# Assignment of the three PSUM matmul buffers to the 70 units of a round, and where the rotation makes up for 70 not being a multiple of three

A Trainium2 kernel in raw Bass, reviewed for correctness before it was run.

## The reference

~~~python
import numpy as np
import jax
import jax.numpy as jnp
def _softmax(x, axis=-1):
    return jax.nn.softmax(x, axis=axis)
def _gelu(x):
    return jax.nn.gelu(x, approximate=True)
def _silu(x):
    return jax.nn.silu(x)
def _sigmoid(x):
    return jax.nn.sigmoid(x)
def _layernorm(x, axis=-1, eps=1e-05):
    m = jnp.mean(x, axis=axis, keepdims=True)
    v = jnp.var(x, axis=axis, keepdims=True)
    return (x - m) / jnp.sqrt(v + eps)
def _scatter_add(tgt, idx, src, axis=0):
    return tgt.at[idx].add(src)
def _segment_sum(src, seg, n):
    return jax.ops.segment_sum(src, seg, n)
kernel_name = 'mk_rec_standalone_d1_rec_r8_53cfa7'
def setup_inputs(seed: int=0):
    np.random.seed(seed)
    _w = jnp.asarray
    def _rec_inputs():
        import jax
        import jax.numpy as jnp
        _rk = jax.random.key(seed)
        r_x = -0.000392918 + 0.999932 * jax.random.normal(jax.random.fold_in(_rk, 1), (2048, 32, 64), jnp.float32)
        return r_x
    r_x = _rec_inputs()
    def _L0_rec_setup():
        import jax, jax.numpy as jnp
        import numpy as np
        BATCH = 1024
        NUM_FIELDS = 32
        EMBED_DIM = 64
        NUM_IX = NUM_FIELDS * (NUM_FIELDS - 1) // 2
        key = jax.random.key(seed)
        kx, kk = jax.random.split(key)
        x = jax.random.normal(kx, (BATCH, NUM_FIELDS, EMBED_DIM), dtype=jnp.float32)
        fan = EMBED_DIM + EMBED_DIM
        limit = float(np.sqrt(6.0 / fan))
        kernel = jax.random.uniform(kk, (EMBED_DIM, NUM_IX, EMBED_DIM), dtype=jnp.float32, minval=-limit, maxval=limit)
        return {'x': x, 'kernel': kernel}
    _L0_rec_all = _L0_rec_setup()
    _L0_rec_in = {k: v for k, v in _L0_rec_all.items() if k in ('kernel',)}
    del _L0_rec_all
    return {'r_x': r_x, 'L0_rec_kernel': _L0_rec_in['kernel']}
def reference(r_x, L0_rec_kernel):
    import jax
    import jax.numpy as jnp
    def _L0_rec_ref(x, kernel):
        import jax, jax.numpy as jnp
        import numpy as np
        BATCH = 1024
        NUM_FIELDS = 32
        EMBED_DIM = 64
        NUM_IX = NUM_FIELDS * (NUM_FIELDS - 1) // 2
        num_fields = x.shape[1]
        row, col = np.triu_indices(num_fields, k=1)
        p = x[:, row]
        q = x[:, col]
        out = jnp.einsum('bni,oni,bno->bn', p, kernel, q)
        return out
    y = _L0_rec_ref(r_x, L0_rec_kernel)
    return y
_drawn_inputs = setup_inputs
def setup_inputs(seed=0):
    import zlib
    import numpy as np
    out = dict(_drawn_inputs(seed))
    spreads = {}
    factors = {}
    for name, (base, spread) in spreads.items():
        noise = np.random.default_rng([zlib.crc32(name.encode()), seed]).standard_normal(out[name].shape)
        drawn = base * np.exp(spread * noise) if base else spread * noise
        out[name] = jnp.asarray(drawn.astype(out[name].dtype))
    for name, factor in factors.items():
        out[name] = (out[name] * factor).astype(out[name].dtype)
    return out
~~~

## The kernel before

This version passed the check below.

~~~python
from contextlib import ExitStack
import concourse.bass as bass
from concourse import mybir
BATCH = 2048
FIELDS = 32
E = 64
PAIRS = FIELDS * (FIELDS - 1) // 2
NAT = 4
XT = (FIELDS - NAT) // 2
ROUNDS = XT // 2
SINGLE = XT - 1
TILES = 2 * SINGLE + 1
PLACES = SINGLE
CH = 512
CHUNKS = BATCH // CH
HB = BATCH // 2
BT = BATCH // 128
RW = NAT * E
PIECES = 4
PB = BT // PIECES
CORNER = NAT - 1
BLK = 4 * 128
KRING = 3
TBUF, PBUF = 3, 7
GROUP = SINGLE + 1
SUM_LAG = 2
ROW_LAG = 4
def steps(rows_after, tiles):
    out = []
    for t in tiles:
        out.append(("tile", t))
        out += [("row", r) for r, after in rows_after.items() if t in after]
    return out
EVEN_STEPS = steps({0: (0, 1, 3, 4), 1: (6, 7, 9, 10)}, range(0, SINGLE + 1))
ODD_STEPS = steps({2: (15, 16, 18, 19), 3: (21, 22, 23, 24)}, range(SINGLE + 1, TILES))
UNITS = []
for kind, n in EVEN_STEPS + ODD_STEPS:
    if kind == "tile":
        UNITS += [("tile", n, 0), ("tile", n, 1)]
    else:
        UNITS.append(("row", n, sum(u[:2] == ("row", n) for u in UNITS)))
NU = len(UNITS)
ROW_UNITS = [l for l, u in enumerate(UNITS) if u[0] == "row"]
CORNER_UNITS = CORNER * PIECES
T_OF = [l % TBUF for l in range(NU)]
if NU % TBUF == 1:
    T_OF[-1] = 1
P_OF = [l % PBUF for l in range(NU)]
SLOTS = [("row", 0), ("row", 0), 0, 1, 2, 3, 4, 5, ("row", 1), ("row", 1), 6, 7, 8, 9, 10, 11,
         12, SINGLE, SINGLE, 14, ("row", 2), ("row", 2), 15, 16, 17, 18, 19, 20,
         ("row", 3), ("row", 3), 21, 22, 23, 24, 25, 26]
BLOCKS = len(SLOTS) // 4
def slot_of(tile):
    return SLOTS.index(tile)
def last_unit_of_block(b):
    readers = SLOTS[4 * b:4 * b + 4]
    return max(l for l, u in enumerate(UNITS) if (u[:2] if u[0] == "row" else u[1]) in readers)
def last_unit_of_tile(tile):
    return UNITS.index(("tile", tile, 1))
def user_before(l, buffers):
    for back, units in ((0, range(l - 1, -1, -1)), (1, range(NU - 1, l, -1))):
        for m in units:
            if buffers[m] == buffers[l]:
                return back, m
def second_row(place, j):
    most = j if isinstance(j, int) else ROUNDS - 2
    return 0 if place + most < PLACES else (j + (place + 16 - PLACES)) // 16
def build(nc, x, xn, w, wc, out, out_rows):
    f32, f32r = mybir.dt.float32, mybir.dt.float32r
    ALU, ACT, AX = mybir.AluOpType, mybir.ActivationFunctionType, mybir.AxisListType
    ctx = ExitStack()
    with ctx:
        def sb(name, shape, dt=f32):
            return ctx.enter_context(nc.sbuf_tensor(name, shape, dt))
        def sem(name):
            return ctx.enter_context(nc.semaphore(name))
        xs = sb("xs", [128, XT + 2, BATCH])
        xnat = xs[:, XT:XT + 2, :].rearrange("p a b -> p (a b)").rearrange("p (t n) -> p t n", n=RW)
        stack = sb("stack", [128, 4 * BATCH], f32r)
        kraw = sb("kraw", [128, BLK])
        khi = sb("khi", [128, KRING, BLK], f32r)
        klo = sb("klo", [128, KRING, BLK], f32r)
        prod = sb("prod", [128, PBUF, HB])
        sums = sb("sums", [128, CH])
        row_sums = sb("row_sums", [128, 2, BT, 2, NAT])
        ones = sb("ones", [128, 64])
        tps = ctx.enter_context(nc.psum_tensor("tps", [128, TBUF, HB], f32))
        rps = ctx.enter_context(nc.psum_tensor("rps", [128, 2, CH], f32))
        first_x = list(range(ROUNDS - 1, XT))
        rest_x = list(range(ROUNDS - 2, -1, -1))
        corner_loaded = [sem("corner_a_half_loaded"), sem("corner_a_loaded"), sem("corner_b_loaded")]
        xnat_loaded = sem("xnat_loaded")
        x_loaded = {k: sem(f"x_loaded_{k}") for k in first_x}
        x_rest_loaded = sem("x_rest_loaded")
        kraw_loaded = sem("kraw_loaded")
        ones_zeroed = sem("ones_zeroed")
        ones_ready = sem("ones_ready")
        khi_ready = sem("khi_ready")
        klo_ready = sem("klo_ready")
        xtmp_ready = sem("xtmp_ready")
        xhi_ready = sem("xhi_ready")
        xlo_ready = sem("xlo_ready")
        t_ready = sem("t_ready")
        prod_ready = sem("prod_ready")
        tile_summed = sem("tile_summed")
        halves_added = sem("halves_added")
        row_sums_zeroed = sem("row_sums_zeroed")
        row_reduced = sem("row_reduced")
        sums_copied = sem("sums_copied")
        sums_stored = sem("sums_stored")
        rows_stored = [sem("even_rows_stored"), sem("odd_rows_stored")]
        def units_before(i):
            return NU * i + CORNER_UNITS
        def blocks_before(i):
            return BLOCKS * i + CORNER
        def halves_before(i):
            return 8 * i + 2 * CORNER
        def pieces_before(i):
            return 4 * PIECES * i + CORNER_UNITS
        def row_of(engine, i):
            return ROUNDS - 1 - i if isinstance(i, int) else engine.snap(i * -1 + (ROUNDS - 1))
        block = ctx.enter_context(nc.Block())
        @block.sync
        def _(sp):
            def load_corner(n):
                if n:
                    sp.wait_ge(klo_ready, n)
                for top in (0, E):
                    sp.dma_start(kraw[top:top + E, :RW], wc[n]).then_inc(kraw_loaded, 16)
            def load_block(i, b):
                sp.wait_ge(klo_ready, blocks_before(i) + b)
                for top in (0, E):
                    sp.dma_start(kraw[top:top + E, :], w[i, b]).then_inc(kraw_loaded, 16)
            def load_x(k):
                sp.dma_start(xs[:, k, :], x[k]).then_inc(x_loaded[k], 16)
            load_corner(0)
            sp.dma_start(xs[:, 0, :HB], x[XT, :, :HB]).then_inc(corner_loaded[0], 16)
            sp.dma_start(xs[:, 0, HB:], x[XT, :, HB:]).then_inc(corner_loaded[1], 16)
            load_corner(1)
            sp.dma_start(xs[0:E, 1, :], x[XT + 1, 0:E, :]).then_inc(corner_loaded[2], 16)
            load_corner(2)
            sp.dma_start(xnat, xn).then_inc(xnat_loaded, 16)
            for k in first_x[:2]:
                load_x(k)
            for b in range(BLOCKS):
                load_block(0, b)
                if b < 3:
                    for k in first_x[2 + 2 * b:4 + 2 * b]:
                        load_x(k)
                elif b < 6:
                    sp.wait_ge(xlo_ready, halves_before(0))
                    for k in rest_x[2 * (b - 3):2 * (b - 2)]:
                        sp.dma_start(xs[:, k, :], x[k]).then_inc(x_rest_loaded, 16)
            with sp.Fori(1, ROUNDS) as i:
                for b in range(BLOCKS):
                    load_block(i, b)
        @block.scalar
        def _(act):
            def split_half(k, odd, slot, h):
                src = slice(E * odd, E * odd + E)
                dst = slice(E * (1 - odd), E * (1 - odd) + E)
                at = slot * BATCH + h * HB
                source = xs[src, k, h * HB:(h + 1) * HB]
                nc.scalar.activation(stack[src, at:at + HB], source, ACT.Copy).then_inc(xtmp_ready, 1)
                nc.scalar.activation(stack[dst, at:at + HB], source, ACT.Copy).then_inc(xhi_ready, 1)
            def even_half(i, j, n, h, first):
                if h == 0:
                    if first:
                        act.wait_ge(t_ready, PIECES if n == 0 else CORNER_UNITS)
                        act.wait_ge(x_loaded[ROUNDS + i if n else j], 16)
                    else:
                        act.wait_ge(t_ready, units_before(i - 1) + last_unit_of_tile(SINGLE - 1 + n) + 1)
                split_half(ROUNDS + i if n else j, 0, n, h)
            def odd_half(i, j, n, h):
                if h == 0:
                    act.wait_ge(t_ready, units_before(i))
                split_half(ROUNDS + i if n else j, 1, 2 + n, h)
            def weights(i, b, back=0):
                n = b % KRING
                act.wait_ge(kraw_loaded, 32 * (blocks_before(i) + b + 1))
                if back == "corner":
                    act.wait_ge(t_ready, (b + 1) * PIECES)
                else:
                    act.wait_ge(t_ready, units_before(i - back) + last_unit_of_block((b - KRING) % BLOCKS) + 1)
                nc.scalar.activation(khi[:, n, :], kraw[:, :], ACT.Copy).then_inc(khi_ready, 1)
            def store_rows(i, odd):
                act.wait_ge(row_reduced, pieces_before(i) + 2 * PIECES * (odd + 1))
                act.dma_start(out_rows[i, odd], row_sums[:, odd]).then_inc(rows_stored[odd], 16)
            def store_sums(i, odd, first):
                act.wait_ge(tile_summed, TILES * i + (TILES if odd else GROUP))
                if not first or odd:
                    act.wait_ge(sums_stored, 16 * (2 * i + odd))
                nc.scalar.activation(sums[:, :], rps[:, odd, :], ACT.Copy).then_inc(sums_copied, 1)
                act.wait_ge(sums_copied, 2 * i + odd + 1)
                act.dma_start(out[2 * i + odd], sums[:, :]).then_inc(sums_stored, 16)
            def corner():
                for n in range(CORNER):
                    act.wait_ge(kraw_loaded, 32 * (n + 1))
                    nc.scalar.activation(khi[:, n, :RW], kraw[:, :RW], ACT.Copy).then_inc(khi_ready, 1)
                    for h in range(2):
                        act.wait_ge(corner_loaded[2 if n == 2 else max(n, h)], 16)
                        split_half(n // 2, n % 2, (0, 2, 1)[n], h)
            def even_part(i, j, first):
                weights(i, 2, "corner" if first else 1)
                odd_half(i, j, 0, 0)
                if not first:
                    store_sums(i - 1, 1, False)
                    store_rows(i - 1, 1)
                weights(i, 3)
                odd_half(i, j, 0, 1)
                weights(i, 4)
                odd_half(i, j, 1, 0)
                odd_half(i, j, 1, 1)
                weights(i, 5)
            def odd_part(i, following, j, last, first=False):
                weights(i, 6)
                if not last:
                    even_half(following, j, 0, 0, False)
                store_sums(i, 0, first)
                store_rows(i, 0)
                if not last:
                    even_half(following, j, 0, 1, False)
                weights(i, 7)
                if not last:
                    even_half(following, j, 1, 0, False)
                weights(i, 8)
                if not last:
                    even_half(following, j, 1, 1, False)
                    weights(following, 0, 1)
                    weights(following, 1, 1)
            corner()
            for h in range(2):
                even_half(0, ROUNDS - 1, 0, h, True)
                weights(0, h, "corner")
            for h in range(2):
                even_half(0, ROUNDS - 1, 1, h, True)
            act.wait_ge(row_reduced, CORNER_UNITS)
            for odd in range(2):
                act.dma_start(out_rows[ROUNDS, odd], row_sums[:, odd]).then_inc(rows_stored[odd], 16)
            even_part(0, ROUNDS - 1, True)
            act.wait_ge(x_rest_loaded, 16 * len(rest_x))
            odd_part(0, 1, ROUNDS - 2, False, True)
            even_part(1, ROUNDS - 2, False)
            with act.Fori(2, ROUNDS) as i:
                j = row_of(act, i)
                odd_part(i - 1, i, j, False)
                even_part(i, j, False)
            odd_part(ROUNDS - 1, ROUNDS, None, True)
            store_sums(ROUNDS - 1, 1, False)
            store_rows(ROUNDS - 1, 1)
            act.wait_ge(sums_stored, 16 * 2 * ROUNDS)
            for odd in range(2):
                act.wait_ge(rows_stored[odd], 16 * (ROUNDS + 1))
        @block.gpsimd
        def _(pool):
            nc.gpsimd.memset(row_sums[:, :, :, :, :], 0.0).then_inc(row_sums_zeroed, 1)
            nc.gpsimd.memset(ones[:, :], 0.0).then_inc(ones_zeroed, 1)
            pool.wait_ge(ones_zeroed, 1)
            nc.gpsimd.memset(ones[0:E, 32:33], 1.0).then_inc(ones_ready, 1)
            nc.gpsimd.memset(ones[E:2 * E, 33:34], 1.0).then_inc(ones_ready, 1)
            pool.wait_ge(ones_ready, 2)
            pool.wait_ge(row_sums_zeroed, 1)
            def low_half(k, odd, slot, h, nth):
                src = slice(E * odd, E * odd + E)
                at = slot * BATCH + h * HB
                pool.wait_ge(xtmp_ready, nth)
                nc.gpsimd.tensor_tensor(stack[src, at:at + HB], xs[src, k, h * HB:(h + 1) * HB],
                                        stack[src, at:at + HB].bitcast(f32), ALU.subtract).then_inc(xlo_ready, 1)
            def even_half(i, j, n, h):
                low_half(ROUNDS + i if n else j, 0, n, h, halves_before(i) + 2 * n + h + 1)
            def odd_half(i, j, n, h, blocks, pieces):
                pool.wait_ge(klo_ready, blocks)
                if not (isinstance(pieces, int) and pieces == 0):
                    pool.wait_ge(halves_added, 2 * pieces)
                low_half(ROUNDS + i if n else j, 1, 2 + n, h, halves_before(i) + 4 + 2 * n + h + 1)
                pool.wait_ge(xlo_ready, halves_before(i) + 4 + 2 * n + h + 1)
            def weights(i, b, cols=BLK, nth=None):
                n = b % KRING
                pool.wait_ge(khi_ready, blocks_before(i) + b + 1 if nth is None else nth)
                nc.gpsimd.tensor_tensor(klo[:, n, :cols], kraw[:, :cols], khi[:, n, :cols].bitcast(f32),
                                        ALU.subtract).then_inc(klo_ready, 1)
            def piece(i, n):
                l = ROW_UNITS[n]
                v = prod[:, P_OF[l], :].rearrange("p (n o) -> p n o", o=E)
                pool.wait_ge(prod_ready, units_before(i) + l + 1)
                for m, width in enumerate((E // 2, E // 4)):
                    if m:
                        pool.wait_ge(halves_added, 2 * (4 * PIECES * i + n) + 1)
                    nc.gpsimd.tensor_tensor(v[:, :, 0:width], v[:, :, 0:width], v[:, :, width:2 * width],
                                            ALU.add).then_inc(halves_added, 1)
            def even_part(i, j):
                blocks, pieces = blocks_before(i), 4 * PIECES * i
                weights(i, 2)
                piece(i, 0)
                piece(i, 1)
                odd_half(i, j, 0, 0, blocks + 3, pieces + 2)
                piece(i, 2)
                piece(i, 3)
                weights(i, 3)
                odd_half(i, j, 0, 1, blocks + 4, pieces + 4)
                piece(i, 4)
                weights(i, 4)
                piece(i, 5)
                odd_half(i, j, 1, 0, blocks + 5, pieces + 6)
                piece(i, 6)
                piece(i, 7)
                odd_half(i, j, 1, 1, blocks + 5, pieces + 8)
                weights(i, 5)
            def odd_part(i, following, j, last):
                weights(i, 6)
                if not last:
                    even_half(following, j, 0, 0)
                piece(i, 8)
                piece(i, 9)
                if not last:
                    even_half(following, j, 0, 1)
                piece(i, 10)
                weights(i, 7)
                piece(i, 11)
                if not last:
                    even_half(following, j, 1, 0)
                weights(i, 8)
                piece(i, 12)
                piece(i, 13)
                if not last:
                    even_half(following, j, 1, 1)
                    weights(following, 0)
                piece(i, 14)
                piece(i, 15)
                if not last:
                    weights(following, 1)
            for n in range(CORNER):
                weights(0, n, RW, n + 1)
            pool.wait_ge(xlo_ready, halves_before(0))
            even_half(0, ROUNDS - 1, 0, 0)
            weights(0, 0)
            even_half(0, ROUNDS - 1, 0, 1)
            weights(0, 1)
            even_half(0, ROUNDS - 1, 1, 0)
            even_half(0, ROUNDS - 1, 1, 1)
            even_part(0, ROUNDS - 1)
            with pool.Fori(1, ROUNDS) as i:
                j = row_of(pool, i)
                odd_part(i - 1, i, j, False)
                even_part(i, j)
            odd_part(ROUNDS - 1, ROUNDS, None, True)
        @block.tensor
        def _(pe):
            def x_parts(odd, place, j, c):
                at = 2 * odd * BATCH + c * CH + second_row(place, j) * BATCH
                return stack[:, at:at + CH] if isinstance(at, int) else stack[:, bass.ds(at, CH)]
            def tile_half(j, tile, h, buf):
                if tile == SINGLE:
                    terms = [(slot_of(tile), lambda c: stack[:, 2 * BATCH + c * CH:2 * BATCH + (c + 1) * CH]),
                             (slot_of(tile) + 1, lambda c: stack[:, BATCH + c * CH:BATCH + (c + 1) * CH])]
                else:
                    odd = int(tile > SINGLE)
                    terms = [(slot_of(tile), lambda c: x_parts(odd, tile - (SINGLE + 1) * odd, j, c))]
                passes = [(part, slot, x_of) for slot, x_of in terms for part in (khi, klo)]
                for m, (part, slot, x_of) in enumerate(passes):
                    at = slot % 4 * 128
                    for c in range(2):
                        last = nc.tensor.matmul(tps[:, buf, c * CH:(c + 1) * CH],
                                                part[:, slot // 4 % KRING, at:at + 128], x_of(2 * h + c),
                                                start=m == 0, stop=m == len(passes) - 1)
                return last
            def row_piece(stack_slot, ring, piece, buf, skip=0):
                for t in range(PB):
                    first = stack_slot * BATCH + (piece * PB + t) * 128
                    for part in (khi, klo):
                        last = nc.tensor.matmul(tps[:, buf, t * RW + skip * E:(t + 1) * RW],
                                                stack[:, first:first + 128], part[:, ring, skip * E:RW],
                                                start=part is khi, stop=part is klo)
                return last
            def unit(i, j, l, first):
                kind, n, h = UNITS[l]
                back, user = user_before(l, T_OF)
                pe.wait_ge(prod_ready, units_before(i) if first and back else units_before(i - back) + user + 1)
                slot = slot_of(n) if kind == "tile" else SLOTS.index(("row", n))
                if h == 0:
                    last_slot = slot + (n == SINGLE and kind == "tile")
                    pe.wait_ge(klo_ready, blocks_before(i) + last_slot // 4 + 1)
                half = h if kind == "tile" else h * 2 // PIECES
                need = None
                if kind == "row":
                    need = n
                elif n in (0, SINGLE, SINGLE + 1):
                    need = {0: 0, SINGLE: 2, SINGLE + 1: 2}[n]
                elif (n - (SINGLE + 1) * (n > SINGLE)) + ROUNDS - 1 >= PLACES:
                    need = 1 + 2 * (n > SINGLE)
                if need is not None:
                    pe.wait_ge(xhi_ready, halves_before(i) + 2 * need + half + 1)
                    pe.wait_ge(xlo_ready, halves_before(i) + 2 * need + half + 1)
                if kind == "tile":
                    last = tile_half(j, n, h, T_OF[l])
                else:
                    last = row_piece(n, slot // 4 % KRING, h, T_OF[l])
                last.then_inc(t_ready, 1)
            def sum_tile(i, tile, first):
                odd = int(tile > SINGLE)
                place = tile - GROUP * odd
                if place == 0 and not first:
                    pe.wait_ge(sums_copied, 2 * i - 1 + odd)
                l = last_unit_of_tile(tile)
                pe.wait_ge(prod_ready, units_before(i) + l + 1)
                for c in range(CHUNKS):
                    last = nc.tensor.matmul(rps[32 * c:32 * c + 32, odd, :],
                                            ones[:, 32 - 2 * place:64 - 2 * place],
                                            prod[:, P_OF[l - 1 + c // 2], c % 2 * CH:(c % 2 + 1) * CH],
                                            start=place == 0, stop=place == GROUP - 1 - odd)
                last.then_inc(tile_summed, 1)
            def sums_due(i, l, first):
                for tile in range(TILES):
                    second = tile
                    if last_unit_of_tile(second) + SUM_LAG == l:
                        sum_tile(i, tile, first)
            def round_(i, j, first):
                for l in range(NU):
                    unit(i, j, l, first)
                    if not first:
                        sums_due(i - 1, l + NU, False)
                    sums_due(i, l, first)
            for n in range(CORNER_UNITS):
                row, piece = n // PIECES, n % PIECES
                if n >= TBUF:
                    pe.wait_ge(prod_ready, n - TBUF + 1)
                pe.wait_ge(klo_ready, row + 1)
                pe.wait_ge(xhi_ready, 2 * row + piece * 2 // PIECES + 1)
                pe.wait_ge(xlo_ready, 2 * row + piece * 2 // PIECES + 1)
                row_piece((0, 2, 1)[row], row, piece, n % TBUF, row + 1).then_inc(t_ready, 1)
            pe.wait_ge(ones_ready, 2)
            round_(0, ROUNDS - 1, True)
            with pe.Fori(1, ROUNDS) as i:
                j = row_of(pe, i)
                round_(i, j, False)
            sum_tile(ROUNDS - 1, TILES - 1, False)
        @block.vector
        def _(dve):
            def reduce_row(buf, half, place, piece, terms, skip=0):
                v = prod[:, buf, :].rearrange("p (t c o) -> p t c o", c=NAT, o=E)[:, :, skip:, 0:terms]
                nc.vector.tensor_reduce(row_sums[:, half, piece * PB:(piece + 1) * PB, place, skip:], v,
                                        AX.X, ALU.add).then_inc(row_reduced, 1)
            def multiply_row(piece, tbuf, pbuf, skip=0):
                def of(a):
                    return a.rearrange("p (t n) -> p t n", n=RW)[:, :, skip * E:]
                nc.vector.tensor_tensor(of(prod[:, pbuf, :]), of(tps[:, tbuf, :]),
                                        xnat[:, piece * PB:(piece + 1) * PB, skip * E:],
                                        ALU.mult).then_inc(prod_ready, 1)
            def multiply_half(i, j, tile, h, tbuf, pbuf):
                b = slice(h * HB, (h + 1) * HB)
                if tile == SINGLE:
                    for rows, k in ((slice(0, E), j), (slice(E, 2 * E), ROUNDS + i)):
                        last = nc.vector.tensor_tensor(prod[rows, pbuf, :], tps[rows, tbuf, :],
                                                       xs[rows, k, b], ALU.mult)
                else:
                    place = tile if tile < SINGLE else tile - SINGLE - 1
                    second = second_row(place, j)
                    k = j + (place + 1) if isinstance(second, int) and not second else \
                        (j * (second * -1 + 1) + (place + 1)) % (XT + 2)
                    last = nc.vector.tensor_tensor(prod[:, pbuf, :], tps[:, tbuf, :], xs[:, k, b], ALU.mult)
                last.then_inc(prod_ready, 1)
            def unit(i, j, l, first):
                kind, n, h = UNITS[l]
                back, user = user_before(l, P_OF)
                if not (first and back):
                    if UNITS[user][0] == "tile":
                        dve.wait_ge(tile_summed, TILES * (i - back) + UNITS[user][1] + 1)
                    else:
                        dve.wait_ge(row_reduced, pieces_before(i - back) + ROW_UNITS.index(user) + 1)
                dve.wait_ge(t_ready, units_before(i) + l + 1)
                if kind == "tile":
                    multiply_half(i, j, n, h, T_OF[l], P_OF[l])
                else:
                    multiply_row(h, T_OF[l], P_OF[l])
            def reduce_due(i, l):
                due = l - ROW_LAG
                if due in ROW_UNITS:
                    _, row, piece = UNITS[due]
                    n = ROW_UNITS.index(due)
                    if n in (0, 2 * PIECES):
                        dve.wait_ge(rows_stored[row // 2], 16 * (i + 1))
                    dve.wait_ge(halves_added, 2 * (4 * PIECES * i + n + 1))
                    reduce_row(P_OF[due], row // 2, row % 2, piece, E // 4)
            def round_(i, j, first):
                for l in range(NU):
                    reduce_due(i, l)
                    if first and UNITS[l][0] == "tile" and UNITS[l][2] == 0 and UNITS[l][1] + 1 < len(first_x):
                        dve.wait_ge(x_loaded[first_x[UNITS[l][1] + 1]], 16)
                    unit(i, j, l, first)
            for n in range(CORNER):
                src = slice(E * (n % 2), E * (n % 2) + E)
                for h in range(2):
                    at = (0, 2, 1)[n] * BATCH + h * HB
                    dve.wait_ge(xtmp_ready, 2 * n + h + 1)
                    nc.vector.tensor_tensor(stack[src, at:at + HB], xs[src, n // 2, h * HB:(h + 1) * HB],
                                            stack[src, at:at + HB].bitcast(f32), ALU.subtract)\
                        .then_inc(xlo_ready, 1)
            dve.wait_ge(xnat_loaded, 16)
            dve.wait_ge(row_sums_zeroed, 1)
            for n in range(CORNER_UNITS + 1):
                if n < CORNER_UNITS:
                    if n >= PBUF:
                        dve.wait_ge(row_reduced, n - PBUF + 1)
                    dve.wait_ge(t_ready, n + 1)
                    multiply_row(n % PIECES, n % TBUF, n % PBUF, n // PIECES + 1)
                if n:
                    row, piece = (n - 1) // PIECES, (n - 1) % PIECES
                    dve.wait_ge(prod_ready, n)
                    reduce_row((n - 1) % PBUF, row // 2, row % 2, piece, E, row + 1)
            dve.wait_ge(row_reduced, CORNER_UNITS)
            dve.wait_ge(x_loaded[first_x[0]], 16)
            round_(0, ROUNDS - 1, True)
            dve.wait_ge(x_rest_loaded, 16 * len(rest_x))
            with dve.Fori(1, ROUNDS) as i:
                j = row_of(dve, i)
                round_(i, j, False)
def tiles_of_round(i):
    j = ROUNDS - 1 - i
    even = [(2 * j, k) for k in range(j + 1, XT)] + [(2 * (XT - 1 - j), k) for k in range(XT - j, XT)]
    return even, [(r + 1, k) for r, k in even]
def rows_of_round(i):
    j = ROUNDS - 1 - i
    return 2 * j, 2 * (XT - 1 - j), 2 * j + 1, 2 * (XT - 1 - j) + 1
def pair_number(r, c):
    return r * FIELDS - r * (r + 1) // 2 + c - r - 1
def kernel(r_x, L0_rec_kernel):
    import numpy as np
    import concourse.bacc as bacc
    from concourse.bass_utils import run_bass_kernel_spmd
    x = np.asarray(r_x)
    wk = np.asarray(L0_rec_kernel)
    xt = np.ascontiguousarray(x.transpose(1, 2, 0)).reshape(FIELDS // 2, 2 * E, BATCH)
    xn = np.ascontiguousarray(x[:, FIELDS - NAT:].reshape(BT, 128, RW).transpose(1, 0, 2))
    by_in = wk.transpose(2, 1, 0)
    by_out = wk.transpose(0, 1, 2)
    wt = np.zeros((ROUNDS, E, 4 * BLOCKS, 2, E), wk.dtype)
    wc = np.zeros((CORNER, E, NAT, E), wk.dtype)
    order = np.zeros((2 * ROUNDS, 16, 2), np.int64) - 1
    row_order = np.zeros((ROUNDS + 1, 2, 2, NAT), np.int64) - 1
    last_fields = range(FIELDS - NAT, FIELDS)
    for i in range(ROUNDS):
        j = ROUNDS - 1 - i
        for odd, tiles in enumerate(tiles_of_round(i)):
            for s, (r, k) in enumerate(tiles):
                for m in range(2):
                    n = pair_number(r, 2 * k + m)
                    wt[i, :, slot_of(s + (SINGLE + 1) * odd), m] = by_in[:, n]
                    order[2 * i + odd, s, m] = n
        top = pair_number(2 * j, 2 * j + 1)
        low = pair_number(2 * (XT - 1 - j), 2 * (XT - 1 - j) + 1)
        wt[i, :, slot_of(SINGLE), 0] = by_out[:, top]
        wt[i, :, slot_of(SINGLE) + 1, 1] = by_in[:, low]
        order[2 * i, SINGLE] = top, low
        for row, r in enumerate(rows_of_round(i)):
            for m, c in enumerate(last_fields):
                n = pair_number(r, c)
                wt[i, :, SLOTS.index(("row", row)) + m // 2, m % 2] = by_in[:, n]
                row_order[i, row // 2, row % 2, m] = n
    for row in range(CORNER):
        for m in range(row + 1, NAT):
            n = pair_number(FIELDS - NAT + row, FIELDS - NAT + m)
            wc[row, :, m] = by_in[:, n]
            row_order[ROUNDS, row // 2, row % 2, m] = n
    wt = np.ascontiguousarray(wt.reshape(ROUNDS, E, BLOCKS, BLK).transpose(0, 2, 1, 3))
    wc = wc.reshape(CORNER, E, RW)
    f32 = mybir.dt.float32
    nc = bacc.Bacc("TRN2", target_bir_lowering=False, num_devices=1)
    arrays = {"x_t": xt, "x_nat": xn, "w_t": wt, "w_corner": wc}
    args = [nc.dram_tensor(name, a.shape, f32, kind="ExternalInput").ap() for name, a in arrays.items()]
    args += [nc.dram_tensor("sums_t", (2 * ROUNDS, 128, CH), f32, kind="ExternalOutput").ap(),
             nc.dram_tensor("row_sums_t", (ROUNDS + 1, 2, 128, BT, 2, NAT), f32, kind="ExternalOutput").ap()]
    build(nc, *args)
    got = run_bass_kernel_spmd(nc, [arrays], core_ids=[0]).results[0]
    tiles = np.asarray(got["sums_t"]).reshape(2 * ROUNDS, CHUNKS, 32, CH).transpose(1, 3, 0, 2).reshape(BATCH, -1)
    rows = np.asarray(got["row_sums_t"]).transpose(3, 2, 0, 1, 4, 5).reshape(BATCH, -1)
    result = np.empty((BATCH, PAIRS), x.dtype)
    for source, where in ((tiles, order.reshape(-1)), (rows, row_order.reshape(-1))):
        result[:, where[where >= 0]] = source[:, where >= 0]
    return result
~~~

## The change

A round has 70 units and three PSUM buffers, so a plain rotation would give the last unit of one round and the first of the next the same buffer. The earlier version handled this by giving the last unit another buffer, which made the reuse tight at the round boundary. This version moves the irregular step to the first half of the single tile, at the turn from even to odd rows. The odd half then rotates in step, the round ends on buffer 2, and the next begins on buffer 0.

~~~diff
--- before.py
+++ after.py
@@ -41,11 +41,11 @@
         UNITS.append(("row", n, sum(u[:2] == ("row", n) for u in UNITS)))
 NU = len(UNITS)
 ROW_UNITS = [l for l, u in enumerate(UNITS) if u[0] == "row"]
 CORNER_UNITS = CORNER * PIECES
-T_OF = [l % TBUF for l in range(NU)]
-if NU % TBUF == 1:
-    T_OF[-1] = 1
+assert NU % TBUF == 1
+TURN = UNITS.index(("tile", SINGLE, 0))
+T_OF = [l % TBUF if l < TURN else (l - 2) % TBUF if l == TURN else (l - 1) % TBUF for l in range(NU)]
 P_OF = [l % PBUF for l in range(NU)]
 SLOTS = [("row", 0), ("row", 0), 0, 1, 2, 3, 4, 5, ("row", 1), ("row", 1), 6, 7, 8, 9, 10, 11,
          12, SINGLE, SINGLE, 14, ("row", 2), ("row", 2), 15, 16, 17, 18, 19, 20,
          ("row", 3), ("row", 3), 21, 22, 23, 24, 25, 26]
~~~

## The check

The check is the build for the chip, then a run in the instruction-level simulator with its race detector on. The run must end, and the outputs must be finite and agree with the reference within bounds. The ways it can end:

A. it passes
B. a data race: two accesses to the same memory (SBUF, PSUM or DRAM) that nothing orders, a PSUM bank conflict among them
C. a semaphore race: a wait that different increments can meet, or an increment or clear that is not ordered with a wait and can change what the wait sees
D. deadlock or hang: instructions wait on each other for ever, whether the build finds the cycle, the simulator stops, or the run times out
E. NaN or inf turns up in an output or on the way
F. wrong values: finite, but they differ from the reference by more than the check allows
G. a read of memory that was never written or still holds another tile's data, or an access out of bounds
H. the build refuses the kernel: no space, an operand or instruction that the hardware rules do not allow, or a check of the builder such as low-precision accumulation
I. the chip stops the program with an error

## The review, before the run

**Numbers.** Even steps give 14·2 + 8 = 36 units and odd steps 13·2 + 8 = 34, so `NU` = 70. `assert NU % TBUF == 1` holds. Tile 13 is the last even step, so `TURN` = 34. `T_OF` for units 31 to 38 is 1, 2, 0, 2, 1, 2, 0, 1. Units 67, 68, 69 take 0, 1, 2, and the next round starts 0, 1, 2. No two consecutive units share a buffer.

**Reuse of `tps` (the changed part).** PE writes `tps[:, T_OF[l]]` and DVE reads it. The order comes from `pe.wait_ge(prod_ready, ...)`, whose value is derived from `user_before(l, T_OF)`.
- Unit 34, buffer 2: previous user 32, so it waits for unit 32's product.
- Unit 35, buffer 1: previous user 31. This value is lower than the one before and already met.
- Unit 36, buffer 2: previous user 34. Unit 37, buffer 0: 33. Unit 38, buffer 1: 35.
- Units 0, 1, 2 of a later round: 67, 68, 69 with `back` = 1.
- Round 0: units 0, 1, 2 have `first and back`, and wait for all 12 corner products.

DVE indexes with the same `T_OF[l]` after `dve.wait_ge(t_ready, units_before(i) + l + 1)`. No buffer number or lag is hard-coded elsewhere.

**Single tile.** Unit 34 is read by two DVE instructions, and only the second increments `prod_ready`. DVE runs them in order. The old unit 37 already relied on this same increment to reuse unit 34's buffer, so unit 36 needs nothing new.

**PSUM banks.** `tps` is 3 × 4 KiB and `rps` 2 × 2 KiB, all 16 KiB. Each unit buffer is two whole banks. The Trainium skill's "PSUM — Partial Sum Buffer" page forbids two engines on one bank and quadrant at once. PE on buffer 2 (unit 36) overlaps at most DVE on buffer 1 (unit 35). Start flags stay inside a unit.

**Deadlock, the least trusted place.** Units 34 and 36 now wait only two units back.
- PE 34 needs DVE 32. DVE 32 needs the sum of tile 9 (issued after unit 27) and the reduce of row unit 26 (at DVE step 30). That reduce needs Pool piece 6, which needs product 26 and the preceding `odd_half(i, j, 1, 0, ...)`. The Act half behind that follows `weights(i, 4)`, which needs `t_ready` only to unit 15.
- PE 36 needs DVE 34. DVE 34 follows the reduce of unit 29, hence Pool piece 7 and product 29. Its product slot belonged to unit 27, whose tile 10 is summed after unit 30.
- `sum_tile` for tile 12 runs after unit 35 and needs product 33. Tile 13 runs after unit 37 and needs product 35. Both units are already issued.
- At the boundary, unit 0 waits for 67 and unit 1 for 68. DVE 67 follows the reduce of unit 62, so it needs Pool piece 14. That piece follows `weights(following, 0)`, whose Act side waits for unit 53. No cycle appears.

**Semaphore counts.** Each unit still raises `t_ready` and `prod_ready` once. Totals stay 12 + 70·i. `prod_ready` has only DVE as producer.

**Implied ordering.** Unit 1 no longer waits for product 69, but `sum_tile` for tile 26 waits for it itself. Stack and weight reuse are guarded by `t_ready`, `klo_ready` and `xlo_ready`, not by the PSUM rotation. `P_OF` is unchanged, with 70 divisible by 7.

**Shapes, values, uninitialised reads.** Operands, slices and arithmetic are unchanged. A unit fills its whole `tps` buffer before DVE reads it. The skipped corner columns are not read.

Chances: A 94%, B 2%, C 0.5%, D 2%, E 0.2%, F 0.7%, G 0.3%, H 0.2%, I 0.1%.

Forecast: A

## The result

The version passed the check.

## An earlier try

An earlier version of this change deadlocked:

~~~text
DeadlockException: Deadlock detected!
simulate(): machine quiescent with 6 timeline(s) still parked — deadlock:
  core 0 I-1968: parked on SemWait { wait: SyncWait { sync_type: semaphore, id: 122, ant_name: Some("prod_ready"), wait_mode: sem_ge_reg, wait_value: None, wait_reg: Some("PE_tmp_1964") }, receive_overhead_ns: 12 }
  core 0 I-311: parked on SemWait { wait: SyncWait { sync_type: semaphore, id: 126, ant_name: Some("row_reduced"), wait_mode: sem_ge_imm, wait_value: Some(28), wait_reg: None }, receive_overhead_ns: 4 }
  core 0 I-3385: parked on SemWait { wait: SyncWait { sync_type: semaphore, id: 126, ant_name: Some("row_reduced"), wait_mode: sem_ge_reg, wait_value: None, wait_reg: Some("DVE_tmp_3381") }, receive_overhead_ns: 11 }
  core 0 I-4178: parked on SemWait { wait: SyncWait { sync_type: semaphore, id: 117, ant_name: Some("klo_ready"), wait_mode: sem_ge_reg, wait_value: None, wait_reg: Some("SP_tmp_151") }, receive_overhead_ns: 0 }
  core 0 I-4226: parked on DeviceAcquire { device: Engine { engine: Pool, component: WAIT_STAGE }, role: OTHER, parts: DeviceParts { mask: 65535, mode: 0 } }
[cut]
~~~

From that version to this one:

~~~diff
--- before.py
+++ after.py
@@ -24,7 +24,7 @@
 TBUF, PBUF = 3, 7
 GROUP = SINGLE + 1
 SUM_LAG = 2
-ROW_LAG = 5
+ROW_LAG = 4
 def steps(rows_after, tiles):
     out = []
     for t in tiles:
@@ -42,9 +42,9 @@
 NU = len(UNITS)
 ROW_UNITS = [l for l, u in enumerate(UNITS) if u[0] == "row"]
 CORNER_UNITS = CORNER * PIECES
-T_OF = [l % TBUF for l in range(NU)]
-if NU % TBUF == 1:
-    T_OF[-1] = 1
+assert NU % TBUF == 1
+TURN = UNITS.index(("tile", SINGLE, 0))
+T_OF = [l % TBUF if l < TURN else (l - 2) % TBUF if l == TURN else (l - 1) % TBUF for l in range(NU)]
 P_OF = [l % PBUF for l in range(NU)]
 SLOTS = [("row", 0), ("row", 0), 0, 1, 2, 3, 4, 5, ("row", 1), ("row", 1), 6, 7, 8, 9, 10, 11,
          12, SINGLE, SINGLE, 14, ("row", 2), ("row", 2), 15, 16, 17, 18, 19, 20,
~~~

## Why

**What orders the accesses.** The change touches only `T_OF`. PE indexes `tps` with `T_OF[l]`, and DVE reads through the same list. Reuse is guarded by `back, user = user_before(l, T_OF)` followed by `pe.wait_ge(prod_ready, ...)`. The wait is computed from the list, so the new rotation brings its own matching guard.

**The irregular place.** Units 31 to 38 take buffers 1, 2, 0, 2, 1, 2, 0, 1. Unit 34 waits for product 32, and unit 36 waits for product 34. Those are the only two-unit distances.

The old list had the same distances at the round's end, where unit 69 waited for 67 and the next unit 1 for 69. Now units 67, 68, 69 take 0, 1, 2, and the next round's units 0, 1, 2 wait for exactly those. The tight spot moved, and the run ended.

**The single tile.** Unit 34 is read by two DVE instructions. Only the second raises the semaphore, through `last.then_inc(prod_ready, 1)`. Unit 36 relies on that increment, as unit 37 did before the change.

**Round 0.** Units 0, 1 and 2 have their previous user in the wrapped round. They wait for `units_before(i)`, which is 12: all the corner products.

**What a slip would do.** Using `(l - 1) % TBUF` at `TURN` too would give units 33 and 34 the same buffer 0. The derived wait would then be for the unit just before, which costs overlap. A literal wait distance of three would instead let PE overwrite unit 34's buffer unguarded. Neither was run.

**The earlier try.** It used the old `T_OF`. Compared with the version before, which passed, it differs only in `ROW_LAG = 5`. The lag alone therefore decides between those two, and the rotation is not the cause.

- `round_` calls `reduce_due(i, l)` for `l in range(NU)`, so `l` ends at 69.
- The row units are 2, 5, 10, 13, 18, 21, 26, 29, 40, 43, 48, 51, 56, 59, 62, 65.
- With a lag of 5, unit 65 is due at `l` = 70, which never comes. With 4 it is due at 69, the last step.
- Round 0 therefore leaves `row_reduced` at 12 + 15 = 27.

In DVE's order, trip i = 1 comes after that. Its unit 2 has product buffer 2, whose previous user is unit 65 of round 0. It waits for `pieces_before(i - back) + ROW_UNITS.index(user) + 1` = 12 + 15 + 1 = 28. The next reduce DVE could run is for unit 2 itself, at `l` = 7, behind the parked wait. DVE is thus waiting for an increment that its own earlier code left out.

Act waits for the same number. `store_rows(0, 1)`, in the straight-line `even_part(1, ...)`, needs 12 + 16 = 28, and the tool prints `row_reduced` with `wait_value: Some(28)`. The register-valued `row_reduced` wait fits DVE's unit 2.

PE's park on `prod_ready` follows from DVE stopping. With 84 products made, the first wait it cannot meet is unit 5's, for 85. SP's `klo_ready` and Pool's stage are further downstream.

**What stays open.** The new rotation with a lag of 5 was not run. The count above does not involve `T_OF`, so it should stop the same way. No timing is shown, so whether the moved irregularity saves time is not settled. The last part of the deadlock report is cut.

## On a chip

The "PSUM — Partial Sum Buffer" page of the Trainium skill says that two engines accessing one bank and quadrant at the same time raise an error on the chip, so the `prod_ready` and `t_ready` waits must hold under real timing; the code orders every pair counted here, but no chip run is shown. How the chip rounds the `f32r` copies that the high and low parts depend on is supported by nothing shown.

## The review in hindsight

The forecast was right. The deciding steps were writing out the buffers around unit 34 and the round boundary, and noting that the `prod_ready` wait is derived from `T_OF` itself. Tracing the two-unit waits through DVE, Pool and Act then closed the deadlock question.

One count is missing. The review totals `t_ready` and `prod_ready` per round, but not `row_reduced`. It places the reduces of units 26, 29 and 62 without checking that the last one, unit 65, still falls inside the loop. It does, at 65 + 4 = 69, with nothing to spare. The code there is unchanged from a passing version, so the forecast did not suffer, but this is the edge on which the earlier try failed.

## What to carry to other kernels

When a loop does delayed work for step `l - lag`, check that the last item plus the lag is still inside the loop, or that a tail drains it; one step too many here left a semaphore at 27 against waits for 28. When buffers are reassigned, look first at whether the reuse wait is computed from the same list or written as a literal distance. When an earlier version differs in two places, compare it with every passing version before saying which difference stopped it.
